# A change to a kernel

A Trainium2 kernel in Tile for eight cores. Each change is traced through the code before it is run; then its result is given, and at the end why.

## The inputs

From the reference program:

~~~python
kernel_name = 'mk_early_fusion_d1_tok_img1024_r4_6d58b0'
~~~

The reference program's inputs, by name, type and shape, before any split over the cores:

~~~text
x: bfloat16 [64, 3, 96, 96]
txt: bfloat16 [64, 32, 256]
L0_tok_W: bfloat16 [256, 768]
L0_tok_b: bfloat16 [256]
L0_tok_cls_token: bfloat16 [1, 1, 256]
L0_tok_pos_embedding: bfloat16 [1, 37, 256]
L0_attn_Wqkv: bfloat16 [256, 768]
L0_attn_bqkv: bfloat16 [768]
L0_attn_Wout: bfloat16 [256, 256]
L0_attn_bout: bfloat16 [256]
L0_ffn_wg: bfloat16 [256, 8]
L0_ffn_w1: bfloat16 [8, 256, 1024]
L0_ffn_b1: bfloat16 [8, 1024]
L0_ffn_w2: bfloat16 [8, 1024, 256]
L0_ffn_b2: bfloat16 [8, 256]
~~~

## The kernel

This version passes the check below. Parts that the changes do not touch are left out, as marked.

~~~python
import concourse.bass as bass
import concourse.tile as tile
from concourse import mybir
from concourse.libnrt import TRN2_NUM_CORES_PER_NODE, PhysicalAddress, get_dma_mask_from_physical, logical_to_physical_core_id
from concourse.masks import make_identity
from concourse.kernels.custom_comms.mesh import tile_mesh_allgather_device
F32 = mybir.dt.float32
BF = mybir.dt.bfloat16
U32 = mybir.dt.uint32
ALU = mybir.AluOpType
ACTF = mybir.ActivationFunctionType
AX = mybir.AxisListType
NT = 552
NTP = 640
E = 8
C = 192
CA = 128
CB = C - CA
CAP = 1104.0
GROUPS = [list(range(8))]
NP = [128, 128, 108, 108, 80]
def local_to_global():
    t = [[b * 69 + 37 + n for b in range(4 * i, 4 * i + 4) for n in range(32)] for i in range(2)]
    t += [[b * 69 + 1 + n for b in bs for n in range(36)] for bs in ((0, 1, 2), (3, 4, 5), (6, 7))]
    t[4] += [b * 69 for b in range(8)]
    return t
def input_shard_spec():
    s = (("core_a", "core_b", "hbm"), None, None)
    return {"x": s + (None,), "txt": s}
def kernel(tc, ins, outs):
    nc = tc.nc
    out = outs[0]
    x, txt = ins["x"], ins["txt"]
    pid = nc.vector.partition_id()
    nc.scalar.preload_act_table_set("natural_log_exp_and_others")
    with tc.sbuf_pool(name="const", bufs=1) as cp, tc.sbuf_pool(name="sb", bufs=1) as sb, \
            tc.tile_pool(name="dr", bufs=1, space=bass.MemoryType.DRAM) as dr, \
            tc.sbuf_pool(name="pP", bufs=2) as pPool:
        ea_cm = tc.sbuf_pool(name="ea", bufs=1)
        ea = ea_cm.__enter__()
        ET = mybir.EngineType
        ms = tc.manual_schedule(engines={ET.PE, ET.Activation, ET.DVE, ET.Pool})
        ms.__enter__()
        xs = [ea.tile([96, 768], BF, name=f"xs{c}") for c in range(3)]
        for c, eng in enumerate((nc.sync, nc.scalar, nc.sync)):
            eng.dma_start(out=xs[c][:], in_=x[:, c].rearrange("b (r s) w -> b r (s w)", s=8))
        Wn = ea.tile([128, 2, 768], BF, name="Wn")
        for c, eng in enumerate((nc.scalar, nc.sync)):
            eng.dma_start(out=Wn[:, c], in_=ins["L0_tok_W"][c * 128:c * 128 + 128, :])
        V = ea.tile([39, 256], BF, name="V")
        nc.scalar.dma_start(out=V[0:37], in_=ins["L0_tok_pos_embedding"][0])
        T = ea.tile([128, 2, 256], BF, name="T")
        nc.sync.dma_start(out=T[:], in_=txt.rearrange("(t b) n d -> (b n) t d", t=2))
        nc.scalar.dma_start(out=V[37:38], in_=ins["L0_tok_cls_token"][0])
        nc.sync.dma_start(out=V[38:39], in_=ins["L0_tok_b"].rearrange("(o d) -> o d", o=1))
        Wqkv = ea.tile([128, 2, 768], BF, name="Wqkv")
        nc.sync.dma_start(out=Wqkv[:], in_=ins["L0_attn_Wqkv"].rearrange("(c p) e -> p c e", p=128))
        bqkv = ins["L0_attn_bqkv"].rearrange("(o d) -> o d", o=1)
        bkv = ea.tile([1, 512], BF, name="bkv")
        nc.sync.dma_start(out=bkv[:], in_=bqkv[:, 256:768])
        Vb = ea.tile([33, 256], BF, name="Vb")
        nc.sync.dma_start(out=Vb[32:33], in_=bqkv[:, 0:256])
        nc.sync.dma_start(out=Vb[0:32], in_=ins["L0_ffn_b1"].rearrange("e (j d) -> (e j) d", j=4))
        boutB = ea.tile([128, 256], BF, name="boutB")
        nc.sync.dma_start(out=boutB[:], in_=ins["L0_attn_bout"][:].partition_broadcast(128))
        Wout = ea.tile([128, 2, 256], BF, name="Wout")
        nc.sync.dma_start(out=Wout[:], in_=ins["L0_attn_Wout"].rearrange("(c p) e -> p c e", p=128))
        wg = sb.tile([128, 2, 8], BF, name="wg")
        nc.sync.dma_start(out=wg[:], in_=ins["L0_ffn_wg"].rearrange("(c p) e -> p c e", p=128))
        b2 = sb.tile([8, 256], BF, name="b2")
        nc.sync.dma_start(out=b2[:], in_=ins["L0_ffn_b2"][:, :])
        w1 = [sb.tile([128, 2, 1024], BF, name=f"w1_{e}") for e in range(E)]
        w2 = [sb.tile([128, 8, 256], BF, name=f"w2_{e}") for e in range(E)]
        for e in range(E):
            nc.sync.dma_start(out=w1[e][:], in_=ins["L0_ffn_w1"][e].rearrange("(c p) h -> p c h", p=128))
            nc.sync.dma_start(out=w2[e][:], in_=ins["L0_ffn_w2"][e].rearrange("(c p) d -> p c d", p=128))
        gp = nc.gpsimd
        def iota(ap, pattern, base, mult=0):
            gp.iota(ap, pattern=pattern, base=base, channel_multiplier=mult, allow_small_or_imprecise_dtypes=True)
        ones = cp.tile([128, 512], BF, name="ones")
        nc.vector.memset(ones[:], 1.0)
        S = ea.tile([39, 3, 128], BF, name="S")
        nc.vector.memset(S[:], 0.0)
        eps = cp.tile([128, 1], F32, name="eps")
        nc.vector.memset(eps[:], 1e-5)
        avgf = cp.tile([128, 128], F32, name="avgf")
        nc.vector.memset(avgf[:], 1.0 / 256)
        onesf = cp.tile([1, 128], F32, name="onesf")
        nc.vector.memset(onesf[:], 1.0)
        ident = cp.tile([128, 128], BF, name="ident")
        make_identity(nc, ident[:])
        origc = cp.tile([128, 5], F32, name="origc")
        pv = cp.tile([128, 4], F32, name="pv")
        iota(pv[:, 0:1], [[0, 1]], 0, 1)
        gp.tensor_scalar(out=pv[:, 1:2], in0=pv[:, 0:1], scalar1=36.0, scalar2=33.0, op0=ALU.is_ge, op1=ALU.mult)
        gp.tensor_scalar(out=pv[:, 2:3], in0=pv[:, 0:1], scalar1=72.0, scalar2=None, op0=ALU.is_ge)
        gp.tensor_scalar(out=pv[:, 3:4], in0=pv[:, 0:1], scalar1=69.0, scalar2=-4968.0 - 415.0, op0=ALU.mult, op1=ALU.add)
        for t in range(2):
# ... lines 99 to 102 left out
        gp.tensor_tensor(out=pv[:, 3:4], in0=pv[:, 3:4], in1=pv[:, 2:3], op=ALU.mult)
        gp.tensor_scalar(out=pv[:, 2:3], in0=pv[:, 2:3], scalar1=33.0, scalar2=None, op0=ALU.mult)
        gp.tensor_tensor(out=pv[:, 3:4], in0=pv[:, 3:4], in1=pv[:, 1:2], op=ALU.add)
        gp.tensor_tensor(out=pv[:, 1:2], in0=pv[:, 1:2], in1=pv[:, 2:3], op=ALU.add)
# ... lines 107 to 109 left out
        iota69 = cp.tile([128, 8], F32, name="iota69")
        iota(iota69[:], [[69, 8]], 0)
        def pick(ap, pattern, base):
            gp.affine_select(out=ap, in_=ap, pattern=pattern, compare_op=ALU.not_equal, fill=1.0, base=base,
                             channel_multiplier=1)
# ... lines 115 to 120 left out
        identf = cp.tile([128, 128], F32, name="identf")
        gp.tensor_copy(out=identf[:], in_=ident[:])
        sel = cp.tile([128, 5, 8], F32, name="sel")
        sel2 = cp.tile([128, 5, 8], F32, name="sel2")
        def image_select():
            nc.vector.tensor_tensor(out=sel[:], in0=origc[:].unsqueeze(2).to_broadcast([128, 5, 8]),
                                    in1=iota69[:].unsqueeze(1).to_broadcast([128, 5, 8]), op=ALU.subtract)
            nc.vector.tensor_scalar(out=sel2[:], in0=sel[:], scalar1=69.0, scalar2=None, op0=ALU.is_lt)
            nc.vector.scalar_tensor_tensor(out=sel[:], in0=sel[:], scalar=0.0, in1=sel2[:], op0=ALU.is_ge, op1=ALU.mult)
        iotaN = ea.tile([128, NTP], F32, name="iotaN")
        origr = ea.tile([128, 5, 128], F32, name="origr")
        Perm = cp.tile([128, 5, NTP], BF, name="Perm")
        L = cp.tile([128, 5, NTP], BF, name="L")
        U = cp.tile([128, 128], BF, name="U")
        iotaC = cp.tile([128, C], BF, name="iotaC")
        iota8 = cp.tile([128, 8], F32, name="iota8")
        iotap = cp.tile([128, 2], F32, name="iotap")
        rmask = cp.tile([128, 8, 8], F32, name="rmask")
        def build_perm(i):
            gp.tensor_scalar(out=Perm[:, i], in0=iotaN[:], scalar1=origc[:, i:i + 1], scalar2=None, op0=ALU.is_equal)
        def routing_consts():
            gp.affine_select(out=U[:], in_=ones[:, 0:128], pattern=[[1, 128]], compare_op=ALU.is_gt, fill=0.0,
                             base=0, channel_multiplier=-1)
            iota(iotaC[:], [[1, C]], 0)
            iota(iota8[:], [[1, 8]], 0)
            for p0, p1, col, base in ((0, 128, 0, 0), (0, 64, 1, CA), (64, 128, 1, CA)):
                iota(iotap[p0:p1, col:col + 1], [[0, 1]], base, 1)
            gp.memset(rmask[:], 1.0)
            gp.affine_select(out=rmask[:], in_=rmask[:], pattern=[[1, 8], [-1, 8]], compare_op=ALU.is_gt,
                             fill=0.0, base=0, channel_multiplier=0)
        def build_L():
            gp.memset(origr[:], 2000.0)
            iota(origr[:, 0:2, :].rearrange("p t (b n) -> p (t b) n", b=4), [[69, 8], [1, 32]], 37)
            for j, nb in enumerate((3, 3, 2)):
                iota(origr[:, 2 + j, 0:36 * nb].rearrange("p (b n) -> p b n", b=nb), [[69, nb], [1, 36]], 1 + 207 * j)
            iota(origr[:, 4, 72:80], [[69, 8]], 0)
            for i in range(5):
                gp.tensor_scalar(out=L[:, i], in0=origr[:].rearrange("p j q -> p (j q)"), scalar1=origc[:, i:i + 1],
                                 scalar2=None, op0=ALU.is_gt)
        xq = ea.tile([96, 3, 6, 8, 16], BF, name="xq")
        xT = ea.tile([128, 3, 2, 288], BF, name="xT")
        Wt = ea.tile([128, 6, 256], BF, name="Wt")
        VT = sb.tile([128, 2, 33], F32, name="VT")
        wgf = sb.tile([128, 2, 8], F32, name="wgf")
        xnT = ea.tile([128, 2, NTP], BF, name="xnT")
        hres = ea.tile([128, 5, 256], F32, name="hres")
        kvw = ea.tile([128, 5, 256], BF, name="kvw")
        kn = sb.tile([128, 5], F32, name="kn")
        selrk = sb.tile([128, 5, 8], BF, name="selrk")
        qb = ea.tile([128, 2, NTP], BF, name="qb")
        sqq = ea.tile([128, 2, NTP], BF, name="sqq")
        qk = ea.tile([128, 2, NTP], BF, name="qk")
        nc.vector.memset(qk[:, :, 256:NTP], 0.0)
        h2 = ea.tile([128, 5, 256], F32, name="h2")
        h2b = sb.tile([128, 5, 256], BF, name="h2b")
        h2T = ea.tile([128, 5, 2, 128], F32, name="h2T")
        tm = sb.tile([128, 5, 256], BF, name="tm")
        wk_cm = tc.sbuf_pool(name="wk", bufs=5)
        wk = wk_cm.__enter__()
        def rsqrt(out_, in_, bias=None):
            nc.scalar.activation(out=out_, in_=in_, func=ACTF.Ln, **({} if bias is None else {"bias": bias}))
            nc.scalar.activation(out=out_, in_=out_, func=ACTF.Exp, scale=-0.5)
        with tc.psum_pool(name="ps", bufs=8) as pp:
            def ps(shape, dt, nm):
                return pp.tile(shape, dt, name=nm, tag="ps")
            def warm(k):
                w = ps([128, 512], F32, "warm")
                for _ in range(k):
                    nc.tensor.matmul(w[:], lhsT=ones[:, 0:128], rhs=ones[:], start=True, stop=True)
            def x_transpose(c, eng):
                xps = ps([128, 6, 96], BF, "xps")
                for w in range(6):
                    nc.tensor.transpose(xps[:, w, :], xq[:, c, w].rearrange("r s q -> r (s q)"), ident[0:96, 0:96])
                eng(out=xT[:, c].rearrange("p s (r w) -> p s r w", w=6), in_=xps[:].rearrange("p w (r s) -> p s r w", s=2))
            def w_transpose(c, h, eng):
                wps = ps([128, 3, 128], BF, "wps")
                for q in range(3):
                    nc.tensor.transpose(wps[:, q, :], Wn[:, c, (3 * h + q) * 128:(3 * h + q) * 128 + 128], ident[:])
                eng(out=Wt[:, 3 * h:3 * h + 3, c * 128:c * 128 + 128], in_=wps[:])
            hsrc = {0: T[:, 0, :], 1: T[:, 1, :]}
            st, mv, xn, kvp, qps = {}, {}, {}, {}, {}
            rsd = sb.tile([128, 5], F32, name="rsd")
            def patches(j):
                n = (108, 108, 72)[j]
                hps = ps([128, 256], F32, "hps")
                nc.tensor.matmul(hps[:], lhsT=S[:, j, :], rhs=V[:], start=True, stop=False, skip_group_check=True)
                for q in range(6):
                    nc.tensor.matmul(hps[0:n], lhsT=xT[:, q // 2, q % 2, 108 * j:108 * j + n], rhs=Wt[:, q, :],
                                     start=False, stop=(q == 5), skip_group_check=True)
                hsrc[2 + j] = hps[:]
            def ln_stats(i):
                st = wk.tile([128, 6], F32, name="st")
                nc.vector.bn_stats(out=st[:], in_=hsrc[i])
                mv[i] = wk.tile([128, 2], F32, name="mv")
                nc.vector.bn_aggr(out=mv[i][:], in_=st[:])
            def ln_rs(i):
                rsqrt(rsd[:, i:i + 1], mv[i][:, 1:2], eps[:])
            def ln_xn(i):
                xn[i] = wk.tile([128, 256], BF, name="xn")
                nc.vector.tensor_scalar(out=xn[i][:], in0=hsrc[i], scalar1=mv[i][:, 0:1], scalar2=rsd[:, i:i + 1],
                                        op0=ALU.subtract, op1=ALU.mult)
            def ln_transpose(i, eng):
                tps = ps([128, 2, 128], BF, "tps")
                for c in range(2):
                    nc.tensor.transpose(tps[:, c, :], xn[i][:, c * 128:c * 128 + 128], ident[:])
                eng(out=xnT[:, :, i * 128:i * 128 + 128], in_=tps[:])
            def residual(i):
                nc.vector.tensor_tensor(out=hres[:, i], in0=hsrc[i], in1=boutB[:], op=ALU.add)
            def kv_pe(i):
                kvp[i] = ps([128, 512], F32, "kvp")
                nc.tensor.matmul(kvp[i][:], lhsT=ones[0:1, 0:128], rhs=bkv[:], start=True, stop=False)
                for c in range(2):
                    nc.tensor.matmul(kvp[i][:], lhsT=xnT[:, c, i * 128:i * 128 + 128], rhs=Wqkv[:, c, 256:768],
                                     start=False, stop=(c == 1))
            def kv_post(i):
                ks = wk.tile([128, 256], BF, name="ks")
                nc.scalar.copy(out=ks[:], in_=kvp[i][:, 0:256])
                junk = wk.tile([128, 256], BF, name="junk")
                nc.scalar.activation(out=junk[:], in_=kvp[i][:, 0:256], func=ACTF.Square, accum_out=kn[:, i:i + 1])
                nc.vector.tensor_tensor(out=kvw[:, i], in0=ks[:], in1=kvp[i][:, 256:512], op=ALU.mult)
            def rk(i0, i1):
                rsqrt(kn[:, i0:i1], kn[:, i0:i1])
                nc.vector.tensor_tensor(out=selrk[:, i0:i1], in0=sel[:, i0:i1],
                                        in1=kn[:, i0:i1].unsqueeze(2).to_broadcast([128, i1 - i0, 8]), op=ALU.mult)
            def q_pe(t0, t1):
                for m in range(2):
                    qps[m] = ps([128, t1 - t0], F32, "qps")
                    for c in range(2):
                        nc.tensor.matmul(qps[m][:], lhsT=Wqkv[:, c, m * 128:m * 128 + 128], rhs=xnT[:, c, t0:t1],
                                         start=(c == 0), stop=(c == 1))
            def q_post(t0, t1):
                for m in range(2):
                    nc.vector.tensor_scalar(out=qb[:, m, t0:t1], in0=qps[m][:], scalar1=VT[:, m, 32:33], scalar2=None, op0=ALU.add)
                    nc.scalar.activation(out=sqq[:, m, t0:t1], in_=qps[m][:], func=ACTF.Square, bias=VT[:, m, 32:33])
# ... lines 255 to 320 left out
            for c in range(2):
                for i in range(5):
                    nc.tensor.matmul(kvT[:, c, :], lhsT=kvw[0:NP[i], i, c * 128:c * 128 + 128], rhs=selrk[0:NP[i], i],
                                     start=(i == 0 and c == 0), stop=(i == 4), skip_group_check=True)
            kvs = sb.tile([128, 2, 8], BF, name="kvs")
            vcopy(out=kvs[:], in_=kvT[:])
            qnp = ps([128, 5], F32, "qnp")
            for i in range(5):
                for c in range(2):
                    nc.tensor.matmul(qnp[:, i:i + 1], lhsT=sqq[:, c, i * 128:i * 128 + 128], rhs=ones[:, 0:1],
                                     start=(i == 0 and c == 0), stop=(c == 1), skip_group_check=True)
            rq = sb.tile([128, 5], F32, name="rq")
            rsqrt(rq[:], qnp[:])
            def times_kv(c, t0, b0, nb, n):
                f = lambda a: a[:, c, t0:t0 + nb * n].rearrange("p (b n) -> p b n", b=nb)
                nc.vector.tensor_tensor(out=f(qk), in0=f(qb), in1=kvs[:, c, b0:b0 + nb].unsqueeze(2).to_broadcast([128, nb, n]), op=ALU.mult)
# ... lines 337 to 340 left out
            wgr = sb.tile([128, 2, 8], F32, name="wgr")
            nc.scalar.copy(out=wgr[:], in_=wg[:])
            for c in range(2):
                nc.tensor.matmul(gps[:], lhsT=avgf[:], rhs=wgr[:, c], start=(c == 0), stop=(c == 1))
            ops_ = {}
            for i in range(5):
                ops_[i] = ps([128, 256], F32, "ops_")
                for c in range(2):
                    nc.tensor.matmul(ops_[i][:], lhsT=qk[:, c, i * 128:i * 128 + 128], rhs=Wout[:, c, :], start=(c == 0), stop=(c == 1))
            for i in range(5):
                nc.vector.scalar_tensor_tensor(out=h2[:, i], in0=ops_[i][:], scalar=rq[:, i:i + 1], in1=hres[:, i], op0=ALU.mult, op1=ALU.add)
                hps = ps([128, 2, 128], F32, "h2ps")
                for c in range(2):
                    nc.tensor.transpose(hps[:, c, :], h2[:, i, c * 128:c * 128 + 128], identf[:])
                nc.scalar.copy(out=h2T[:, i], in_=hps[:])
            for i in range(5):
                nc.scalar.copy(out=h2b[:, i], in_=h2[:, i])
            nc.vector.tensor_tensor(out=wgf[:], in0=wgr[:], in1=gps[:].unsqueeze(1).to_broadcast([128, 2, 8]), op=ALU.subtract)
            lps = ps([128, 5, 8], F32, "lps")
            for i in range(5):
                for c in range(2):
                    nc.tensor.matmul(lps[:, i, :], lhsT=h2T[:, i, c], rhs=wgf[:, c], start=(c == 0), stop=(c == 1))
            mv2 = sb.tile([128, 5, 2], F32, name="mv2")
            rs2 = sb.tile([128, 5], F32, name="rs2")
            for i in range(5):
                st2 = wk.tile([128, 6], F32, name="st")
# ... lines 367 to 369 left out
            nm = sb.tile([128, 5], F32, name="nm")
# ... lines 371 to 376 left out
            lg = sb.tile([128, 5, 8], F32, name="lg")
            vcopy(out=lg[:], in_=lps[:])
        wk_cm.__exit__(None, None, None)
        ea_cm.__exit__(None, None, None)
        with tc.psum_pool(name="ps2", bufs=1) as pp, tc.psum_pool(name="ps3", bufs=2) as pq, \
                tc.sbuf_pool(name="ff", bufs=2) as ff, tc.sbuf_pool(name="hP", bufs=4) as hP, \
                tc.sbuf_pool(name="tP", bufs=6) as tP, \
                tc.sbuf_pool(name="fin", bufs=1) as fin:
            def misc(shape):
                return pp.tile(shape, F32, name="misc", tag="misc")
            acc = pp.tile([128, 6, 256], F32, name="acc")
            l2g = local_to_global()
            for j in range(5):
                hit = [i for i in range(5) if any(t // 128 == j for t in l2g[i])]
                for n, i in enumerate(hit):
                    nc.tensor.matmul(acc[:, j, :], lhsT=Perm[0:NP[i], i, j * 128:j * 128 + 128], rhs=h2b[0:NP[i], i],
                                     start=(n == 0 and j % 2 == 0), stop=False, skip_group_check=True)
            mx = sb.tile([128, 5, 8], F32, name="mx")
            ix = sb.tile([128, 5, 8], U32, name="ix")
# ... lines 396 to 399 left out
            M = sb.tile([128, 5, 2, 8], BF, name="M")
            nc.vector.tensor_tensor(out=M[:], in0=iota8[:].unsqueeze(1).unsqueeze(1).to_broadcast([128, 5, 2, 8]),
                                    in1=ix[:, :, 0:2].unsqueeze(3).to_broadcast([128, 5, 2, 8]), op=ALU.is_equal)
            Ms = sb.tile([128, 5, 8], BF, name="Ms")
            nc.vector.tensor_tensor(out=Ms[:], in0=M[:, :, 0], in1=M[:, :, 1], op=ALU.add)
            rps = misc([128, 5, 8])
            for i in range(5):
                nc.tensor.matmul(rps[:, i, :], lhsT=U[:], rhs=Ms[:, i], start=(i == 0), stop=(i == 0), skip_group_check=True)
            for i in range(4):
                for j in range(i + 1, 5):
                    nc.tensor.matmul(rps[:, j, :], lhsT=ones[0:NP[i], 0:128], rhs=Ms[0:NP[i], i], start=False, stop=(i == j - 1), skip_group_check=True)
            big = sb.tile([128, 5, 8], F32, name="big")
            nc.vector.tensor_scalar(out=big[:], in0=Ms[:], scalar1=-1000.0, scalar2=1000.0, op0=ALU.mult, op1=ALU.add)
            sp = sb.tile([128, 5, 8], F32, name="sp")
            nc.vector.tensor_tensor(out=sp[:], in0=rps[:], in1=big[:], op=ALU.add)
            Mf = M[:].rearrange("p i k e -> p i (k e)")
            cps = pp.tile([1, 16], F32, name="yps", tag="yps")
            for i in range(5):
                nc.tensor.matmul(cps[:], lhsT=ones[0:NP[i], 0:1], rhs=Mf[0:NP[i], i], start=(i == 0), stop=(i == 4))
            def build_P(e):
                P = pPool.tile([128, 5, C], BF, name="P")
                for i in range(5):
                    nc.vector.tensor_scalar(out=P[:, i, :], in0=iotaC[:], scalar1=sp[:, i, e:e + 1], scalar2=None, op0=ALU.is_equal)
                return P
            Pe = {0: build_P(0)}
            every = sb.tile([1, 8, 16], F32, name="every")
            mine = sb.tile([1, 16], F32, name="mine")
            nc.vector.tensor_copy(out=mine[:], in_=cps[:])
            cnt = sb.tile([1, 9], F32, name="cnt")
            cnti = sb.tile([1, 9], mybir.dt.int32, name="cnti")
            def count():
                nc.vector.tensor_tensor(out=cnt[:, 0:8], in0=mine[:, 0:8], in1=mine[:, 8:16], op=ALU.add)
                nc.vector.tensor_reduce(out=cnt[:, 8:9], in_=cnt[:, 0:8], axis=AX.X, op=ALU.max)
                nc.vector.tensor_copy(out=cnti[:], in_=cnt[:])
            dl = sb.tile([128, 5, 8], F32, name="dl")
            nc.vector.tensor_tensor(out=dl[:], in0=mx[:], in1=mx[:, :, 0:1].to_broadcast([128, 5, 8]), op=ALU.subtract)
            nc.vector.tensor_tensor(out=dl[:], in0=dl[:], in1=rs2[:].unsqueeze(2).to_broadcast([128, 5, 8]), op=ALU.mult)
            ex = sb.tile([128, 5, 8], F32, name="ex")
            nc.scalar.activation(out=ex[:], in_=dl[:], func=ACTF.Exp)
            first_gelu = sb.tile([1, 1], F32, name="first_gelu")
            nc.scalar.activation(out=first_gelu[:], in_=ex[0:1, 0, 0:1], func=ACTF.Gelu)
            xg, hTs, yA, yC, PA, PC = {}, {}, {}, {}, {}, {}
            def mm(*a, **k):
                return lambda: nc.tensor.matmul(*a, **k)
            def gather(e):
                xps = pp.tile([128, 2, C], F32, name="xps")
                xg[e] = ff.tile([128, 2, C], BF, name="xg")
                for c in range(2):
                    for i in range(5):
                        yield mm(xps[:, c, :], lhsT=tm[0:NP[i], i, c * 128:c * 128 + 128], rhs=Pe[e][0:NP[i], i, :],
                                 start=(i == 0), stop=(i == 4))
                yield lambda: nc.vector.tensor_copy(out=xg[e][:], in_=xps[:])
            def layer1(e, hc):
                if hc == 0:
                    hTs[e] = hP.tile([128, 8, C], BF, name="hT")
                hps = pq.tile([128, C], F32, name="hps")
                for c in range(2):
                    nc.tensor.matmul(hps[:], lhsT=w1[e][:, c, hc * 128:hc * 128 + 128], rhs=xg[e][:, c, :],
                                     start=(c == 0), stop=(c == 1))
                r = e * 4 + hc // 2
                nc.scalar.activation(out=hTs[e][:, hc, :], in_=hps[:], func=ACTF.Gelu, bias=VT[:, hc % 2, r:r + 1])
            def layer2_own(e):
                yps = pp.tile([128, 256], F32, name="yps", tag="yps")
                for hc in range(8):
                    yield mm(yps[:], lhsT=hTs[e][:, hc, 0:CA], rhs=w2[e][:, hc, :], start=(hc == 0), stop=(hc == 7))
                yA[e] = sb.tile([128, 256], BF, name=f"yA{e}")
                yield lambda: nc.vector.tensor_copy(out=yA[e][:], in_=yps[:])
            def layer2_shared(p):
                yps = misc([128, 256])
                for hc in range(8):
                    for d in range(2):
                        yield mm(yps[64 * d:64 * d + 64], lhsT=hTs[2 * p + d][:, hc, CA:C], rhs=w2[2 * p + d][:, hc, :],
                                 start=(hc == 0), stop=(hc == 7), skip_group_check=True)
                yC[p] = sb.tile([128, 256], BF, name=f"yC{p}")
                yield lambda: nc.vector.tensor_copy(out=yC[p][:], in_=yps[:])
            def select(PT, p0, p1, col, e):
                nc.vector.scalar_tensor_tensor(out=PT[p0:p1], in0=spB[p0:p1, e, 0:NT], scalar=iotap[p0:p1, col:col + 1],
                                               in1=gB[p0:p1, e, 0:NT], op0=ALU.is_equal, op1=ALU.mult)
            def combine(PT, y):
                for i in range(5):
                    n = min(128, NT - 128 * i)
                    yield mm(acc[0:n, i, :], lhsT=PT[:, i * 128:i * 128 + n], rhs=y[:], start=False, stop=False,
                             skip_group_check=True)
            PTs = {}
            def select_own(e):
                PTs[e] = tP.tile([128, NT], BF, name="PT")
                yield lambda: select(PTs[e], 0, 128, 0, e)
            def select_shared(p):
                PTs["s", p] = tP.tile([128, NT], BF, name="PT")
                yield lambda: select(PTs["s", p], 0, 64, 1, 2 * p)
                yield lambda: select(PTs["s", p], 64, 128, 1, 2 * p + 1)
            def combine_own(e):
                yield from combine(PTs[e], yA[e])
            def combine_shared(p):
                yield from combine(PTs["s", p], yC[p])
            def run(*gens):
                for g in gens:
                    for f in g:
                        f()
            def row_bcast(src, nm, res):
                sbf = sb.tile([128, 5, 8], BF, name=nm + "b")
                nc.vector.tensor_copy(out=sbf[:], in_=src[:])
                rowT = sb.tile([8, NT], BF, name=nm + "T")
                for a, b in ((0, 276), (276, 552)):
                    tps = misc([8, 276])
                    for i in range(5):
                        yield mm(tps[:], lhsT=sbf[0:NP[i], i], rhs=Perm[0:NP[i], i, a:b], start=(i == 0), stop=(i == 4))
                    yield lambda: nc.vector.tensor_copy(out=rowT[:, a:b], in_=tps[:])
                dd = dr.tile([8, NT], BF, name=nm + "D")
                nc.sync.dma_start(out=dd[:], in_=rowT[:])
                bb = sb.tile([128, E, NT], BF, name=nm + "B")
                for e0, e1 in ((0, 2), (2, 8)):
                    nc.sync.dma_start(out=bb[:, e0:e1].rearrange("p e t -> p (e t)"),
                                      in_=dd[e0:e1].rearrange("e t -> (e t)").partition_broadcast(128))
                res.append((rowT, bb))
            spr, gr = [], []
            def ranks():
                kps = misc([128, 5, 16])
                for j in range(5):
                    for i in range(5):
                        yield mm(kps[:, j, :], lhsT=L[0:NP[i], i, j * 128:j * 128 + 128], rhs=Mf[0:NP[i], i],
                                 start=(i == 0 and j == 0), stop=(i == 4), skip_group_check=True)
                yield lambda: nc.vector.tensor_copy(out=rank[:].rearrange("p i k e -> p i (k e)"), in_=kps[:])
            rank = sb.tile([128, 5, 2, 8], F32, name="rank")
            gather0 = gather(0)
            run(gather0)
            tile_mesh_allgather_device(tc, every[:], mine[:], "R p f -> S p R f", replica_groups=GROUPS)
            Pe[1] = build_P(1)
            def step(e, n, *gens):
                rest = (f for g in gens for f in g)
                for hc in range(8):
                    layer1(e, hc)
                    for _ in range(-(-n // 8)):
                        f = next(rest, None)
                        if f is not None:
                            f()
                for f in rest:
                    f()
            def extra_unit(e, base):
                so = fin.tile([128, 5], F32, name="so")
                nc.vector.tensor_scalar(out=so[:], in0=sp[:, :, e], scalar1=float(base), scalar2=None, op0=ALU.subtract)
                P = pPool.tile([128, 5, C], BF, name="P")
                Pg = pPool.tile([128, 5, C], BF, name="P")
                for i in range(5):
                    nc.vector.tensor_scalar(out=P[:, i, 0:128], in0=iotaC[:, 0:128], scalar1=so[:, i:i + 1], scalar2=None, op0=ALU.is_equal)
                    nc.vector.tensor_scalar(out=Pg[:, i, 0:128], in0=iotaC[:, 0:128], scalar1=so[:, i:i + 1],
                                            scalar2=g[:, i, e:e + 1], op0=ALU.is_equal, op1=ALU.mult)
                xps = pp.tile([128, 2, C], F32, name="xps")
                xo = ff.tile([128, 2, C], BF, name="xg")
                for c in range(2):
                    for i in range(5):
                        nc.tensor.matmul(xps[:, c, 0:128], lhsT=tm[0:NP[i], i, c * 128:c * 128 + 128],
                                         rhs=P[0:NP[i], i, 0:128], start=(i == 0), stop=(i == 4))
                nc.vector.tensor_copy(out=xo[:, :, 0:128], in_=xps[:, :, 0:128])
                hT = hP.tile([128, 8, C], BF, name="hT")
                for hc in range(8):
                    hps = pq.tile([128, C], F32, name="hps")
                    for c in range(2):
                        nc.tensor.matmul(hps[:, 0:128], lhsT=w1[e][:, c, hc * 128:hc * 128 + 128], rhs=xo[:, c, 0:128],
                                         start=(c == 0), stop=(c == 1))
                    r = e * 4 + hc // 2
                    nc.scalar.activation(out=hT[:, hc, 0:128], in_=hps[:, 0:128], func=ACTF.Gelu, bias=VT[:, hc % 2, r:r + 1])
                yps = pp.tile([128, 256], F32, name="yps", tag="yps")
                for hc in range(8):
                    nc.tensor.matmul(yps[:], lhsT=hT[:, hc, 0:128], rhs=w2[e][:, hc, :], start=(hc == 0), stop=(hc == 7))
                y = fin.tile([128, 256], BF, name="yo")
                nc.vector.tensor_copy(out=y[:], in_=yps[:])
                PT = tP.tile([128, NT], BF, name="PT")
                for a in (0, 276):
                    pps = misc([128, 276])
                    for i in range(5):
                        nc.tensor.matmul(pps[:], lhsT=Pg[0:NP[i], i, 0:128], rhs=Perm[0:NP[i], i, a:a + 276], start=(i == 0), stop=(i == 4))
                    nc.vector.tensor_copy(out=PT[:, a:a + 276], in_=pps[:])
                run(combine(PT, y))
            def biases():
                for i in range(5):
                    n = min(128, NT - 128 * i)
                    yield mm(acc[0:n, i, :], lhsT=gr[0][0][:, i * 128:i * 128 + n], rhs=b2[:], start=False, stop=False,
                             skip_group_check=True)
            def delayed(fn):
                yield fn
            def capacity():
                mymask = cp.tile([128, 8], F32, name="mymask")
                nc.vector.tensor_copy(out=mymask[:], in_=rmask[:].rearrange("p q r -> p (q r)")[:, bass.ds(pid * 8, 8)])
                evp = misc([128, 128])
                nc.tensor.matmul(evp[:], lhsT=onesf[:], rhs=every[:].rearrange("p r f -> p (r f)"), start=True, stop=True)
                ev = sb.tile([128, 8, 16], F32, name="ev")
                nc.vector.tensor_copy(out=ev[:].rearrange("p r f -> p (r f)"), in_=evp[:])
                evm = sb.tile([128, 8, 16], F32, name="evm")
                nc.vector.tensor_tensor(out=evm[:], in0=ev[:], in1=mymask[:].unsqueeze(2).to_broadcast([128, 8, 16]), op=ALU.mult)
                base = sb.tile([128, 2, 8], F32, name="base")
                nc.vector.tensor_reduce(out=base[:].rearrange("p k e -> p (k e)"), in_=evm[:].rearrange("p r f -> p f r"), axis=AX.X, op=ALU.add)
                t1 = sb.tile([128, 8], F32, name="t1")
                nc.vector.tensor_reduce(out=t1[:], in_=ev[:, :, 0:8].rearrange("p r f -> p f r"), axis=AX.X, op=ALU.add)
                nc.vector.tensor_tensor(out=base[:, 1], in0=base[:, 1], in1=t1[:], op=ALU.add)
                gk = sb.tile([128, 5, 2, 8], F32, name="gk")
                for k in range(2):
                    nc.vector.tensor_tensor(out=gk[:, :, k], in0=rank[:, 0:5, k],
                                            in1=base[:, k:k + 1].to_broadcast([128, 5, 8]), op=ALU.add)
                    nc.vector.scalar_tensor_tensor(out=gk[:, :, k], in0=gk[:, :, k], scalar=CAP, in1=M[:, 0:5, k], op0=ALU.is_lt, op1=ALU.mult)
                    nc.vector.tensor_tensor(out=gk[:, :, k], in0=gk[:, :, k],
                                            in1=gv[:, :, k:k + 1].to_broadcast([128, 5, 8]), op=ALU.mult)
                g = sb.tile([128, 5, 8], F32, name="g")
                nc.vector.tensor_tensor(out=g[:], in0=gk[:, :, 0], in1=gk[:, :, 1], op=ALU.add)
                return g
            def cap_gen():
                gl.append(capacity())
                yield lambda: None
            gl = []
            step(0, 23, gather(1), row_bcast(sp, "sp", spr))
            spB = spr[0][1]
            Pe[2] = build_P(2)
            count()
            z = sb.tile([128, 5], F32, name="z")
            nc.vector.tensor_reduce(out=z[:], in_=ex[:], axis=AX.X, op=ALU.add)
            s2 = sb.tile([128, 5], F32, name="s2")
# ... lines 616 to 618 left out
            gv = sb.tile([128, 5, 2], F32, name="gv")
            nc.vector.tensor_tensor(out=gv[:], in0=ex[:, :, 0:2], in1=s2[:].unsqueeze(2).to_broadcast([128, 5, 2]), op=ALU.mult)
            step(1, 46, gather(2), layer2_own(0), ranks())
            Pe[3] = build_P(3)
            step(2, 39, gather(3), layer2_own(1), cap_gen(), layer2_shared(0))
            g = gl[0]
            Pe[4] = build_P(4)
            step(3, 32, gather(4), row_bcast(g, "g", gr), layer2_own(2))
            gB = gr[0][1]
            Pe[5] = build_P(5)
            step(4, 42, gather(5), layer2_own(3), layer2_shared(1), biases())
            Pe[6] = build_P(6)
            most = nc.values_load(cnti[0:1, 8:9], engines=[ET.PE, ET.Activation, ET.DVE], min_val=0, max_val=2 * NT)
            step(5, 23, gather(6), layer2_own(4), select_own(0), select_own(1), select_shared(0))
            Pe[7] = build_P(7)
            step(6, 47, gather(7), layer2_own(5), combine_own(0), layer2_shared(2), select_own(2), select_own(3),
                 combine_own(1), combine_shared(0))
            step(7, 32, select_shared(1), layer2_own(6), combine_own(2), select_own(4), combine_own(3), select_own(5),
                 combine_shared(1), select_shared(2))
            run(combine_own(4), layer2_own(7), select_own(6), select_own(7), combine_own(5), layer2_shared(3),
                select_shared(3), combine_shared(2), combine_own(6), combine_own(7), combine_shared(3))
            ms.__exit__(None, None, None)
            with tc.If(most > C):
                for e in range(E):
                    extra_unit(e, C)
                with tc.If(most > C + 128):
                    for e in range(E):
                        extra_unit(e, C + 128)
                        extra_unit(e, C + 256)
            ob = fin.tile([128, 5, 256], BF, name="ob")
            for i in range(5):
                (scopy if i % 2 else vcopy)(out=ob[:, i, :], in_=acc[:, i, :])
            allo = fin.tile([128, 8, 1280], BF, name="allo")
            nc.gpsimd.memset(allo[:], 0.0)
            flat = ob[:].rearrange("p i d -> p (i d)")
            with tc.collective(replica_groups=GROUPS, shared_outs=[allo[:]], sems=8) as cc:
                for arm in tc.SwitchCoreId([mybir.EngineType.Pool], n=TRN2_NUM_CORES_PER_NODE):
                    r = arm.logical % 8
                    dst = logical_to_physical_core_id(arm.logical - r)
                    if r:
                        pa = PhysicalAddress.from_phys(dst)
                        cc.remote_dma(allo[:, r, :], flat, remote_sem=cc.sems[r], pid=pa.pnc, routing_id=pa.rid,
                                      dma_engine_mask=get_dma_mask_from_physical(arm.pa.phys, dst))
                    else:
                        cc.wait_entry_barrier(synchronizes=[allo[:]])
                        for s in range(1, 8):
                            m = get_dma_mask_from_physical(logical_to_physical_core_id(arm.logical + s), dst)
                            cc.wait_inc(cc.sems[s], bin(m).count("1"), acquire=[allo[:, s, :]])
            of = out.rearrange("b t d -> (b t) d")
            for r in range(8):
                eng = nc.sync if r % 2 == 0 else nc.scalar
                av = allo[:, r, :].rearrange("p (i d) -> p i d", i=5) if r else ob
                eng.dma_start(out=of[r * NT:r * NT + 512].rearrange("(i p) d -> p i d", p=128), in_=av[:, 0:4, :])
                eng.dma_start(out=of[r * NT + 512:r * NT + NT], in_=av[0:40, 4, :])
~~~

## The check

Each version is built for the chip and then run in the instruction-level simulator with its race detector on. The run must end, and the outputs must be finite and agree with the reference within bounds. A version can fail by a data race, a semaphore race, a deadlock, NaN or inf, wrong values, a read of memory that it has not written, or a refusal by the build. The simulator fills memory that was never written with NaN and refuses most reads of bytes that still belong to an earlier tile. Tile gives a tile its slot at its first write; tiles of one tag take their slots in the order in which the code first writes them, while other ready work may be reordered; a deadlock over slots is found when the kernel is built.

## Change 1, to the kernel above

~~~diff
--- before.py
+++ after.py
@@ -35,7 +35,7 @@
     nc.scalar.preload_act_table_set("natural_log_exp_and_others")
     with tc.sbuf_pool(name="const", bufs=1) as cp, tc.sbuf_pool(name="sb", bufs=1) as sb, \
             tc.tile_pool(name="dr", bufs=1, space=bass.MemoryType.DRAM) as dr, \
-            tc.sbuf_pool(name="pP", bufs=2) as pPool:
+            tc.sbuf_pool(name="pP", bufs=3) as pPool:
         ea_cm = tc.sbuf_pool(name="ea", bufs=1)
         ea = ea_cm.__enter__()
         ET = mybir.EngineType
@@ -384,12 +384,14 @@
                 tc.sbuf_pool(name="fin", bufs=1) as fin:
             def misc(shape):
                 return pp.tile(shape, F32, name="misc", tag="misc")
-            acc = pp.tile([128, 6, 256], F32, name="acc")
+            accs = [pp.tile([128, 2, 256], F32, name=f"acc{b}") for b in range(3)]
+            def acc(j, n=128):
+                return accs[j // 2][0:n, j % 2, :]
             l2g = local_to_global()
             for j in range(5):
                 hit = [i for i in range(5) if any(t // 128 == j for t in l2g[i])]
                 for n, i in enumerate(hit):
-                    nc.tensor.matmul(acc[:, j, :], lhsT=Perm[0:NP[i], i, j * 128:j * 128 + 128], rhs=h2b[0:NP[i], i],
+                    nc.tensor.matmul(acc(j), lhsT=Perm[0:NP[i], i, j * 128:j * 128 + 128], rhs=h2b[0:NP[i], i],
                                      start=(n == 0 and j % 2 == 0), stop=False, skip_group_check=True)
             mx = sb.tile([128, 5, 8], F32, name="mx")
             ix = sb.tile([128, 5, 8], U32, name="ix")
@@ -416,12 +418,12 @@
             cps = pp.tile([1, 16], F32, name="yps", tag="yps")
             for i in range(5):
                 nc.tensor.matmul(cps[:], lhsT=ones[0:NP[i], 0:1], rhs=Mf[0:NP[i], i], start=(i == 0), stop=(i == 4))
+            Pe = {}
             def build_P(e):
-                P = pPool.tile([128, 5, C], BF, name="P")
+                Pe[e] = pPool.tile([128, 5, C], BF, name="P")
                 for i in range(5):
-                    nc.vector.tensor_scalar(out=P[:, i, :], in0=iotaC[:], scalar1=sp[:, i, e:e + 1], scalar2=None, op0=ALU.is_equal)
-                return P
-            Pe = {0: build_P(0)}
+                    nc.vector.tensor_scalar(out=Pe[e][:, i, :], in0=iotaC[:], scalar1=sp[:, i, e:e + 1], scalar2=None, op0=ALU.is_equal)
+            build_P(0)
             every = sb.tile([1, 8, 16], F32, name="every")
             mine = sb.tile([1, 16], F32, name="mine")
             nc.vector.tensor_copy(out=mine[:], in_=cps[:])
@@ -475,11 +477,10 @@
             def select(PT, p0, p1, col, e):
                 nc.vector.scalar_tensor_tensor(out=PT[p0:p1], in0=spB[p0:p1, e, 0:NT], scalar=iotap[p0:p1, col:col + 1],
                                                in1=gB[p0:p1, e, 0:NT], op0=ALU.is_equal, op1=ALU.mult)
-            def combine(PT, y):
-                for i in range(5):
+            def combine(PT, y, tiles=range(5)):
+                for i in tiles:
                     n = min(128, NT - 128 * i)
-                    yield mm(acc[0:n, i, :], lhsT=PT[:, i * 128:i * 128 + n], rhs=y[:], start=False, stop=False,
-                             skip_group_check=True)
+                    yield mm(acc(i, n), lhsT=PT[:, i * 128:i * 128 + n], rhs=y[:], start=False, stop=False, skip_group_check=True)
             PTs = {}
             def select_own(e):
                 PTs[e] = tP.tile([128, NT], BF, name="PT")
@@ -524,7 +525,7 @@
             gather0 = gather(0)
             run(gather0)
             tile_mesh_allgather_device(tc, every[:], mine[:], "R p f -> S p R f", replica_groups=GROUPS)
-            Pe[1] = build_P(1)
+            build_P(1)
             def step(e, n, *gens):
                 rest = (f for g in gens for f in g)
                 for hc in range(8):
@@ -574,7 +575,7 @@
             def biases():
                 for i in range(5):
                     n = min(128, NT - 128 * i)
-                    yield mm(acc[0:n, i, :], lhsT=gr[0][0][:, i * 128:i * 128 + n], rhs=b2[:], start=False, stop=False,
+                    yield mm(acc(i, n), lhsT=gr[0][0][:, i * 128:i * 128 + n], rhs=b2[:], start=False, stop=False,
                              skip_group_check=True)
             def delayed(fn):
                 yield fn
@@ -605,10 +606,15 @@
             def cap_gen():
                 gl.append(capacity())
                 yield lambda: None
+            obs = [fin.tile([128, 2, 256], BF, name=f"ob{b}") for b in range(3)]
+            allo = [fin.tile([128, 8, 2, 256], BF, name=f"allo{b}") for b in range(2)] + [fin.tile([40, 8, 256], BF, name="allo2")]
+            for b in range(3):
+                nc.gpsimd.memset(allo[b][:], 0.0)
             gl = []
+            build_P(2)
             step(0, 23, gather(1), row_bcast(sp, "sp", spr))
             spB = spr[0][1]
-            Pe[2] = build_P(2)
+            build_P(3)
             count()
             z = sb.tile([128, 5], F32, name="z")
             nc.vector.tensor_reduce(out=z[:], in_=ex[:], axis=AX.X, op=ALU.add)
@@ -619,54 +625,64 @@
             gv = sb.tile([128, 5, 2], F32, name="gv")
             nc.vector.tensor_tensor(out=gv[:], in0=ex[:, :, 0:2], in1=s2[:].unsqueeze(2).to_broadcast([128, 5, 2]), op=ALU.mult)
             step(1, 46, gather(2), layer2_own(0), ranks())
-            Pe[3] = build_P(3)
+            build_P(4)
             step(2, 39, gather(3), layer2_own(1), cap_gen(), layer2_shared(0))
             g = gl[0]
-            Pe[4] = build_P(4)
+            build_P(5)
             step(3, 32, gather(4), row_bcast(g, "g", gr), layer2_own(2))
             gB = gr[0][1]
-            Pe[5] = build_P(5)
+            build_P(6)
             step(4, 42, gather(5), layer2_own(3), layer2_shared(1), biases())
-            Pe[6] = build_P(6)
+            build_P(7)
             most = nc.values_load(cnti[0:1, 8:9], engines=[ET.PE, ET.Activation, ET.DVE], min_val=0, max_val=2 * NT)
-            step(5, 23, gather(6), layer2_own(4), select_own(0), select_own(1), select_shared(0))
-            Pe[7] = build_P(7)
-            step(6, 47, gather(7), layer2_own(5), combine_own(0), layer2_shared(2), select_own(2), select_own(3),
-                 combine_own(1), combine_shared(0))
-            step(7, 32, select_shared(1), layer2_own(6), combine_own(2), select_own(4), combine_own(3), select_own(5),
-                 combine_shared(1), select_shared(2))
-            run(combine_own(4), layer2_own(7), select_own(6), select_own(7), combine_own(5), layer2_shared(3),
-                select_shared(3), combine_shared(2), combine_own(6), combine_own(7), combine_shared(3))
-            ms.__exit__(None, None, None)
-            with tc.If(most > C):
+            step(5, 23, gather(6), select_own(0), layer2_own(4), select_own(1), select_shared(0))
+            step(6, 47, gather(7), select_own(2), combine_own(0), layer2_own(5), combine_own(1), select_shared(1),
+                 layer2_shared(2), select_own(3), combine_shared(0))
+            step(7, 32, select_own(4), combine_own(2), layer2_own(6), select_own(5), combine_own(3), combine_shared(1),
+                 select_shared(2), select_own(6))
+            with tc.If(most > C, preferred_fallthrough_block=False):
                 for e in range(E):
                     extra_unit(e, C)
                 with tc.If(most > C + 128):
                     for e in range(E):
                         extra_unit(e, C + 128)
                         extra_unit(e, C + 256)
-            ob = fin.tile([128, 5, 256], BF, name="ob")
-            for i in range(5):
-                (scopy if i % 2 else vcopy)(out=ob[:, i, :], in_=acc[:, i, :])
-            allo = fin.tile([128, 8, 1280], BF, name="allo")
-            nc.gpsimd.memset(allo[:], 0.0)
-            flat = ob[:].rearrange("p i d -> p (i d)")
-            with tc.collective(replica_groups=GROUPS, shared_outs=[allo[:]], sems=8) as cc:
+            run(layer2_shared(3), layer2_own(7), select_shared(3), select_own(7))
+            for b in range(3):
+                tiles = range(2 * b, min(2 * b + 2, 5))
+                for p in (("s", 2), 4, 5, 6, ("s", 3), 7):
+                    run(combine(PTs[p], yA[p] if p in yA else yC[p[1]], tiles))
+                n = 128 if b < 2 else 40
+                k = len(tiles)
+                (scopy if b == 1 else vcopy)(out=obs[b][0:n, 0:k], in_=accs[b][0:n, 0:k])
+            ms.__exit__(None, None, None)
+            with tc.collective(replica_groups=GROUPS, shared_outs=[a[:] for a in allo], sems=3) as cc:
                 for arm in tc.SwitchCoreId([mybir.EngineType.Pool], n=TRN2_NUM_CORES_PER_NODE):
                     r = arm.logical % 8
                     dst = logical_to_physical_core_id(arm.logical - r)
                     if r:
                         pa = PhysicalAddress.from_phys(dst)
-                        cc.remote_dma(allo[:, r, :], flat, remote_sem=cc.sems[r], pid=pa.pnc, routing_id=pa.rid,
-                                      dma_engine_mask=get_dma_mask_from_physical(arm.pa.phys, dst))
+                        for b in range(3):
+                            to = allo[b][:, r].rearrange("p i d -> p (i d)") if b < 2 else allo[b][:, r]
+                            frm = obs[b][:].rearrange("p i d -> p (i d)") if b < 2 else obs[b][0:40, 0]
+                            cc.remote_dma(to, frm, remote_sem=cc.sems[b], pid=pa.pnc, routing_id=pa.rid,
+                                          dma_engine_mask=get_dma_mask_from_physical(arm.pa.phys, dst))
                     else:
-                        cc.wait_entry_barrier(synchronizes=[allo[:]])
-                        for s in range(1, 8):
-                            m = get_dma_mask_from_physical(logical_to_physical_core_id(arm.logical + s), dst)
-                            cc.wait_inc(cc.sems[s], bin(m).count("1"), acquire=[allo[:, s, :]])
-            of = out.rearrange("b t d -> (b t) d")
-            for r in range(8):
-                eng = nc.sync if r % 2 == 0 else nc.scalar
-                av = allo[:, r, :].rearrange("p (i d) -> p i d", i=5) if r else ob
-                eng.dma_start(out=of[r * NT:r * NT + 512].rearrange("(i p) d -> p i d", p=128), in_=av[:, 0:4, :])
-                eng.dma_start(out=of[r * NT + 512:r * NT + NT], in_=av[0:40, 4, :])
+                        cc.wait_entry_barrier(synchronizes=[a[:] for a in allo])
+                        inc = sum(bin(get_dma_mask_from_physical(logical_to_physical_core_id(arm.logical + s), dst)).count("1")
+                                  for s in range(1, 8))
+                        for b in range(3):
+                            cc.wait_inc(cc.sems[b], inc, acquire=[allo[b][:]])
+            of = out.rearrange("b t d -> (b t) d").rearrange("(r t) d -> r t d", r=8)
+            for b in range(3):
+                if b < 2:
+                    dst = of[:, 256 * b:256 * b + 256].rearrange("r (i p) d -> p r i d", p=128)
+                    nc.sync.dma_start(out=dst[:, 0], in_=obs[b][:])
+                    for r in range(1, 8, 2):
+                        nc.scalar.dma_start(out=dst[:, r], in_=allo[b][:, r])
+                        if r < 7:
+                            nc.sync.dma_start(out=dst[:, r + 1], in_=allo[b][:, r + 1])
+                else:
+                    dst = of[:, 512:552].rearrange("r p d -> p r d")
+                    nc.sync.dma_start(out=dst[:, 0], in_=obs[b][0:40, 0])
+                    nc.scalar.dma_start(out=dst[:, 1:8], in_=allo[b][:, 1:8])
~~~

### Trace

1. Hunks in order.
 - `pP` goes from 2 to 3 buffers of [128,5,192] BF.
 - `acc` [128,6,256] F32 becomes `accs`, three [128,2,256] tiles, with `acc(j, n)` as the accessor.
 - `build_P` stores into `Pe[e]` and is called one step earlier from e = 2 on.
 - `combine` takes `tiles`; `biases` uses the accessor.
 - `obs`, `allo` become lists; the three `allo` memsets move ahead of step 0.
 - Steps 5 to 7 reorder selects, layer 2 and combines.
 - `tc.If` moves inside the manual schedule, ahead of the last layer 2 and six combines.
 - Evacuation is per bank, with `ms.__exit__` after it.
 - The collective uses 3 semaphores and three remote DMAs per sender.
 - Output DMAs are rewritten.

2. PSUM banks. An `accs` tile takes 2·256·4 = 2048 B, exactly one bank. Pool ps2 holds misc 1, acc 3, yps 1 and xps (1536 B) 1, which is 6 banks; ps3 holds 2. The total is 8, as before. Start flags: j=0 at n=0 has `start=True` and clears bank 0; j=1 has no start, finds clear bits and overwrites, then adds. j=2 and j=4 clear banks 1 and 2. Later matmuls all use `start=False`. The Trainium skill's PSUM page states that first_mm clears the whole bank over the written quadrants, and no start comes after j=1 in bank 0. The sixth slice, `accs[2][:, 1]`, is never written; the evacuation for b=2 has `tiles = range(4, 5)`, so k=1, and n=40, and it reads only `accs[2][0:40, 0:1]`. That closes it.

3. Slots of P. Three slots: P0, P1 and P2 are written before step 0. `build_P(3)` follows step 0 and needs P0's slot; `run(gather0)` precedes it. `build_P(4)` follows step 1 and needs P1, read by `gather(1)` in step 0. `build_P(7)` follows step 4 and needs P4, read by `gather(4)` in step 3. `gather(7)` in step 6 reads the last one, so `extra_unit` finds all three free for `P` and `Pg`. `Pe[e]` is looked up when a generator runs, after the call that sets it. No reader waits on a later writer.

4. PT slots, six of them. Write order: own0, own1, s0 (step 5); own2, s1, own3 (step 6); own4, own5, s2, own6 (step 7). Combines in step 6 are own0, own1 and s0, leaving own2, s1 and own3 live. In step 7 own4 makes 4, combine own2 makes 3, own5 makes 4, combines own3 and s1 make 2, then s2 and own6 make 4. Nothing waits for a later combine up to here.

5. Question: does `extra_unit` starve, now that four PTs stay live across the If? Each unit writes one `PT` and ends with `run(combine(PT, y))`, so two slots suffice for the 24 units in turn. After the If, `select_shared(3)` and `select_own(7)` bring the live count to 6 of 6. A strict rotation would hand the third extra unit own4's slot, which is released only after the If. However, the scheduler allocates slots from a free pool, so the released slots are taken. It closes on the free pool, and remains the place with most dependence on the builder.

6. The same for `hT`, four slots. At the If, `hTs[6]` and `hTs[7]` are live, since `layer2_shared(3)` and `layer2_own(7)` come later. `hTs[4]` and `hTs[5]` were last read by `layer2_shared(2)` in step 6. Two slots serve the extra units, each released by its own layer 2. `xps`, `yps` and `misc` have one slot each, evacuated on every use before the If. `layer2_shared(3)` takes `misc` and `layer2_own(7)` takes `yps`, with no circular wait between PE and DVE.

7. Dictionary keys and coverage. Combined in steps: own 0 to 3, s0, s1. In the final loop: s2, 4, 5, 6, s3, 7. Together that is 12 of 12, each once per tile. `yA[p] if p in yA else yC[p[1]]`: the key ("s",2) is not in `yA`, so `yC[2]`, made in step 6, is used. `yA[4]` comes from step 5, `yA[5]` from 6, `yA[6]` from 7, and 7 and s3 from the `run` just above the loop. Extra units add to all five tiles before any evacuation. `gB` is set after step 3 and the first select is in step 5; `g` is set before the If. No value is lost.

8. If inside the manual schedule. Its predicate registers are loaded on PE, Activation and DVE, the engines that the body uses. Work after the If is in program order on the same engines. `preferred_fallthrough_block` and nesting inside the manual schedule are builder behaviour that the printed lines neither support nor contradict. `scopy` and `vcopy` are defined in left-out lines, but are called with the same out and in_ form. Bank evacuation: ACT copies bank 1 while PE adds to bank 2, which are distinct tiles, so no bank collision arises; the copy of each bank depends on its own six combines.

9. SBUF. Growth is 1920 B for P and 512 B for obs; allo stays at 8192 + 8192 + 4096 = 20480 B. In the early phase const is about 17 KB, sb about 100 KB (w1 and w2 65.5 KB, two broadcast tiles 17.7 KB), ea about 60 KB, wk 8 KB and pP 5.8 KB, near 191 KB against about 213 KB usable. In the late phase ea and wk give way to about 45 KB. It fits.

10. Early memset and remote writes. `fin` has one slot per name, so no other tile of `fin` shares the `allo` bytes. The memsets sit on Pool well before the collective. Remote writes are held behind the entry barrier for `shared_outs`, which lists all three tiles; rank 0's arm also calls `wait_entry_barrier(synchronizes=[a[:] for a in allo])`. Earlier memsets only move the safe point forward.

11. Remote shapes. b=0,1: `allo[b][:, r]` flattened is [128,512], the source `obs[b]` flattened is [128,512], both fully written. b=2: [40,256] from `obs[2][0:40, 0]`, exactly the rows written.

12. Semaphores. `cc.sems[b]` gets increments from 7 senders. The wait is for `inc`, the sum of the seven mask popcounts. Can one sender's increments stand in for another's? Each sender sends one DMA per b, and the sum is met only when every increment has arrived, so no subset passes the wait. Three DMAs from one sender use three semaphores, which also obeys the DMA page's warning on two transfers sharing a count. Does a 40-partition DMA still give one increment per masked engine? The skill states that under SWDGE all 16 engines post whatever the shape; for a masked remote DMA it does not say, but the same principle fits the code's popcount.

13. Output. 64·69 = 4416 = 8·552, so `of` is [8,552,256]. `dst[:, r]` for b<2 is [128,2,256], matching `obs[b]` and `allo[b][:, r]`; r = 1,3,5,7 go on scalar and 2,4,6 on sync. For b=2, `dst[:, 1:8]` and `allo[b][:, 1:8]` are [40,7,256]. Rows 0 to 511 and 512 to 551 of each rank are each written once. On rank 0 the reads of `allo` follow `wait_inc(..., acquire=[allo[b][:]])`; other ranks read their own zeroed bytes.

14. Weighing. No certain fault was found. The riskiest access is an extra unit's PT and hT write inside the If while four PTs and two hTs are live; it closes on allocation from the free pool and on 6 and 4 slots being enough. Next is the summed semaphore wait, closed by the full sum. The forecast is that the version passes.

Verdict before the run: it passes the check (chance of passing: 77 in 100).

### Result

The version deadlocked.

~~~text
concourse.bass_interp.DeadlockException: Deadlock detected!
Tile hT_1519 (needed by I-1491, BassTileConditionalBlock from kernel.py::643) is waiting for a slot of tag 'hT' (without tag= or offset=, a tile's tag is its name) of pool 'hP' (bufs=4); only 2 of that tag's slots are held (by hT_1325, hT_1423), but this control-flow block can't start until as many are free as its body uses.
If the tiles on a line above must be live at the same time, raise bufs= for their tag or give some of them another tag.
Core 0, ins I-3678, InstMatmult from kernel.py::445 deadlocked waiting for instruction I-2209, InstMatmult from kernel.py::572 to start in instruction I-3678
Core 0, ins I-3678, InstMatmult from kernel.py::445 deadlocked waiting for instruction I-1491, BassTileConditionalBlock from kernel.py::643 to start in instruction I-3678
Core 0, ins I-3678, InstMatmult from kernel.py::445 deadlocked waiting for instruction I-3666, InstMatmult from kernel.py::572 to start in instruction I-3678
Core 0, ins I-3679, InstMatmult from kernel.py::445 deadlocked waiting for instruction I-3678, InstMatmult from kernel.py::445 to start in instruction I-3679
Core 0, ins I-3680, InstMatmult from kernel.py::445 deadlocked waiting for instruction I-3678, InstMatmult from kernel.py::445 to start in instruction I-3680
Core 0, ins I-3680, InstMatmult from kernel.py::445 deadlocked waiting for instruction I-3666, InstMatmult from /op
~~~

## Trying a fix

The message says that the block of line 643, I-1491, needs slots of tag 'hT' in pool 'hP' (bufs=4), while hT_1325 and hT_1423 hold two; two free slots are too few. By program order the holders are `hTs[6]` and `hTs[7]`. Their last readers, `layer2_shared(3)` and `layer2_own(7)`, now follow `tc.If`, and PE matmuls such as I-3678 wait for the block: a cycle. The moved If set it off. Steps 5 and 6 wrongly let the body make do with the leftovers. `PT` has the same slip: s2 and own 4, 5 and 6 stay live, leaving two of six. The message ends cut. A repair must keep the body off tags held across it; separate one-slot tiles in `fin` do that while the late layer 2 and combines stay put.

~~~diff
--- before.py
+++ after.py
@@ -553,5 +553,5 @@
                                          rhs=P[0:NP[i], i, 0:128], start=(i == 0), stop=(i == 4))
                 nc.vector.tensor_copy(out=xo[:, :, 0:128], in_=xps[:, :, 0:128])
-                hT = hP.tile([128, 8, C], BF, name="hT")
+                hT = fin.tile([128, 8, C], BF, name="hTx")
                 for hc in range(8):
                     hps = pq.tile([128, C], F32, name="hps")
@@ -566,5 +566,5 @@
                 y = fin.tile([128, 256], BF, name="yo")
                 nc.vector.tensor_copy(out=y[:], in_=yps[:])
-                PT = tP.tile([128, NT], BF, name="PT")
+                PT = fin.tile([128, NT], BF, name="PTx")
                 for a in (0, 276):
                     pps = misc([128, 276])
~~~

The body then asks one slot each of `hTx` and `PTx`, which nothing outside holds, and every unit ends its own use before the next. `P`, `xg`, `xps`, `hps`, `yps` and `misc` have their last earlier readers ahead of the If. `fin` grows by 3072 + 1120 = 4192 B (the 1104 B of `PTx` padded to a multiple of 32), about 49 KB late against the roughly 68 KB that `ea` and `wk` gave back. What remains is a hidden fault in the new collective, which the run never reached. Chance of passing: 80 in 100.

The patched version passed the check.

The run confirms that the block starts once its `hT` and `PT` have slots of their own in `fin`; the patched version was not run on a chip. Whether the `PT` hunk was needed is not proven. Keeping the body off the held tags is one repair and not, as the try says, the only one: with the late layer 2 and combines ahead of the If, as before the change, the shared tags served. The patch cures the deadlock and keeps the change whole. It gives up 4192 B and the rotation between extra units: each writes `hTx` and `PTx` only after the previous unit has read them.

## Why change 1 failed

A control-flow block does not start until as many slots of a tag are free as its body uses; the message states this rule. The units do reuse slots: the same 24 `hT` tiles passed on `bufs=4` before the change and pass on the single slot of `hTx` in the patch. That reuse does not let the block start on any leftover part of `hP`: with two of the four slots held, the two free ones were too few.

Before the change the If followed the last `run(...)`, so every layer 2 read and every combine was ahead of it and all slots of `hP` and `tP` were free.

On a chip. The build stops while the instructions are being ordered, so no program exists and nothing reaches a chip.

The trace in hindsight. Step 6 went wrong at "Two slots serve the extra units, each released by its own layer 2." It had rightly found `hTs[6]` and `hTs[7]` live at the If, then assumed that slots are handed over unit by unit inside the body. The thing to compare was the body's demand, 24 `hT` tiles in turn on `bufs=4`, with what is free when the block starts, given that the readers of the held tiles are printed behind it.

Step 5 made the same assumption for `PT`: it feared a strict rotation, then closed on a free pool. The message names only `hT`, so whether `PT` would have blocked too is likely but not shown; the patched version takes both out of the shared tags.

Step 6 also found "no circular wait between PE and DVE", looking only at single-slot PSUM tags. Step 8 examined the If's engines and registers but not its slot demand. Step 14 named the right place as the riskiest, then closed it on "6 and 4 slots being enough".

To carry over. When a change puts a Tile `If` ahead of the last readers of a rotating tag that its body also uses, count that tag's slots still held at the block's start against what the whole body takes, which may be every slot of the tag even if one unit needs only one, since the block waits for its slots before it starts. If the block needs a slot that only an instruction held behind it (here by the manual schedule) frees, the result is a deadlock.
